# A change to a kernel

A Trainium2 kernel in raw Bass. Each change is traced through the code before it is run; then its result is given, and at the end why.

## The inputs

From the reference program:

~~~python
kernel_name = 'mk_xattn_ffn_d4_seqx_r8_3eec24'
~~~

The reference program's inputs, by name, type and shape:

~~~text
x: float32 [4, 256, 256]
ctx_2048: float32 [4, 1601, 256]
mask_BxS2_bk0: bool [4, 1601]
L0_ffn_gate_w: float32 [32, 256]
L0_ffn_w_gate_proj: float32 [32, 96, 256]
L0_ffn_w_up_proj: float32 [32, 96, 256]
L0_ffn_w_down_proj: float32 [32, 256, 96]
L1_xattn_decay: float32 []
L1_xattn_W_in: float32 [256, 256]
L1_xattn_b_in: float32 [256]
L1_xattn_W_out: float32 [256, 256]
L1_xattn_b_out: float32 [256]
L1_xattn_gamma: float32 [256]
L1_xattn_beta: float32 [256]
L1_ffn_gate_w: float32 [8, 256]
L1_ffn_router_bias: float32 [8]
L1_ffn_W1: float32 [8, 256, 176]
L1_ffn_W3: float32 [8, 256, 176]
L1_ffn_W2: float32 [8, 176, 256]
L1_ffn_sw1: float32 [352, 256]
L1_ffn_sw3: float32 [352, 256]
L1_ffn_sw2: float32 [256, 352]
L2_xattn_wq: float32 [256, 2048]
L2_xattn_wk: float32 [256, 512]
L2_xattn_wv: float32 [256, 512]
L2_xattn_wo: float32 [2048, 256]
L2_xattn_wk_ctx: float32 [256, 512]
L2_xattn_wv_ctx: float32 [256, 512]
L2_xattn_q_norm_w: float32 [128]
L2_xattn_k_norm_w: float32 [128]
L2_ffn_Wr: float32 [256, 4]
L2_ffn_br: float32 [4]
L2_ffn_Wg: float32 [4, 256, 1024]
L2_ffn_Wu: float32 [4, 256, 1024]
L2_ffn_Wd: float32 [4, 1024, 256]
L3_xattn_Wq: float32 [256, 256]
L3_xattn_Wk: float32 [256, 256]
L3_xattn_Wv: float32 [256, 256]
L3_ffn_w_gate: float32 [1024, 256]
L3_ffn_w_up: float32 [1024, 256]
L3_ffn_w_down: float32 [256, 1024]
~~~

## The kernel

This version passes the check below. Parts that the changes do not touch are left out, as marked.

~~~python
from contextlib import ExitStack
import numpy as np
import concourse.bass as bass
from concourse import mybir
F32 = mybir.dt.float32
F32R = mybir.dt.float32r
BF16 = mybir.dt.bfloat16
F16 = mybir.dt.float16
I32 = mybir.dt.int32
U8 = mybir.dt.uint8
ACT = mybir.ActivationFunctionType
ALU = mybir.AluOpType
AX = mybir.AxisListType
P = 128
B, S, D = 4, 256, 256
# ... lines 16 to 44 left out
class Steps:
    def __init__(self, sem):
        self.sem, self.base, self.done, self.i, self.per = sem, 0, 0, None, 0
    def then(self, engine, instruction):
        instruction.then_inc(self.sem, 1)
        self.done += 1
        value = self.base + self.done
        engine.wait_ge(self.sem, value if self.i is None else self.i * self.per + value)
# ... lines 53 to 57 left out
def program(nc, t, out):
    with ExitStack() as stack:
# ... lines 60 to 76 left out
        ones = sb("ones", [P, P])
# ... lines 78 to 96 left out
        x_upd = sem("x_upd")
# ... lines 98 to 104 left out
        dve_steps = Steps(sem("dve_steps"))
        pool_steps = Steps(sem("pool_steps"))
        out_done = sem("out_done")
        NCONST = 8
        UPDATES = [NT, NT, NT, NT, 2 * B * KH * TB, NT, B * NG, NT]
        X_AT = [sum(UPDATES[:k]) for k in range(len(UPDATES) + 1)]
# ... lines 111 to 215 left out
        def l0x_vector(v):
            v.wait_ge(decay_sig, 1)
            v.wait_ge(consts, NCONST)
            dve_steps.then(v, v.tensor_tensor_scan(decay_geo[:, :], decay_k[:, 0:1].to_broadcast([P, M]),
                                                   ones[:, 0:1].to_broadcast([P, M]), 0.0, ALU.mult, ALU.add))
            dve_steps.then(v, v.tensor_reduce(decay_total[:, :], decay_geo[:, :], AX.X, ALU.add))
            with v.Fori(0, B // 2) as i:
                dve_steps.enter(i, 2 * (5 + 2 * TB))
                for s in range(2):
# ... lines 225 to 244 left out
                    for k in range(TB):
# ... lines 246 to 250 left out
                        v.scalar_tensor_tensor(row, bank(6 + k, D), l0_rec[:, k:k + 1], row,
                                               ALU.mult, ALU.add).then_inc(x_upd, 1)
# ... lines 253 to 284 left out
        def constants_pool(g):
# ... lines 286 to 290 left out
            g.memset(ones[:, :], 1.0).then_inc(consts, 1)
# ... lines 292 to 314 left out
        X_AT_RUN = {0: X_AT[1]}
        OUT_UPD = {0: X_AT[1] + HT, 1: X_AT[1] + 3 * HT, 2: X_AT[1] + 5 * HT, 3: X_AT[1] + 6 * HT}
        L1_UPD = {0: X_AT[1] + 2 * HT, 1: X_AT[1] + 4 * HT}
        assert OUT_UPD[3] == X_AT[4]
        NORMS = {0: [0], 1: [1], 2: [2, 3, 4], 3: [5, 6, 7]}
# ... lines 320 to 379 left out
        ATTENTION_NORMS = (NORMS[3][-1] + 1, NORMS[3][-1] + 2)
        HALF_CP = (2 * len(BLOCKS) + 2, 2 * len(BLOCKS) + 4)
        ATTENTION_STEP = {"stats": 5, "root": 5, "rows": 6, "turn0": 8, "turn1": 10}
        def attention_rows(v, hf):
            v.wait_ge(h_rs, ATTENTION_NORMS[hf] + 1)
            for n in half_tiles(hf):
                ins = v.tensor_scalar(xn[:, n, :], x[:, n, :], mv[:, n, 0:1], rstd[:, n:n + 1], ALU.subtract, ALU.mult)
            ins.then_inc(h_xn, 1)
# ... lines 388 to 408 left out
        def moe_sync(sp, run):
            sp.wait_ge(x_upd, X_AT_RUN[run[0]])
# ... lines 411 to 421 left out
        def norm_root(g, count, hf):
            g.wait_ge(h_ve, count + 1)
            cols = slice(hf * HT, (hf + 1) * HT)
            g.tensor_tensor(rstd[:, cols], veps[:, cols], half_power[:, 0:HT], ALU.pow).then_inc(h_rs, 1)
# ... lines 426 to 433 left out
        def moe_pool(g, run):
            norm_root(g, NORMS[run[0]][-1], 0)
# ... lines 436 to 438 left out
            for k in run:
                new = PREPARED_IN.get(k)
                for i in range(FIRST[k + 1] - FIRST[k]):
# ... lines 442 to 445 left out
                    if new is None:
                        if i == ATTENTION_STEP["root"]:
                            norm_root(g, ATTENTION_NORMS[0], 0)
                        continue
                    hf = BLOCKS[new][1]
                    if at_step("zroot", new, i):
                        norm_root(g, NORMS[new][0], hf)
# ... lines 453 to 457 left out
                    if at_step("yroot", new, i):
                        norm_root(g, NORMS[new][1], hf)
                    if at_step("root", new, i):
                        norm_root(g, NORMS[new][-1], hf)
# ... lines 462 to 485 left out
        def moe_scalar(act, run):
# ... lines 487 to 497 left out
            for k in run:
                new = PREPARED_IN.get(k)
                for i in range(FIRST[k + 1] - FIRST[k]):
# ... lines 501 to 511 left out
                    if new is None:
# ... lines 513 to 522 left out
        def norm_stats(v, rows, hf):
            tiles = half_tiles(hf)
            for n in tiles:
                ins = v.bn_stats(stats[:, n, :], rows(n))
            dve_steps.then(v, ins)
            for n in tiles:
                ins = v.bn_aggr(mv[:, n, :], stats[:, n, :])
            dve_steps.then(v, ins)
            cols = slice(hf * HT, (hf + 1) * HT)
            v.tensor_scalar(veps[:, cols], mv[:, cols, 1], LN_EPS, None, ALU.add).then_inc(h_ve, 1)
        def x_rows(n):
# ... lines 534 to 615 left out
        def add_out(v, k, part):
            v.wait_ge(e_T, 2 * k + part + 1)
            for n in half_tiles(BLOCKS[k][1])[2 * part:2 * part + 2]:
                v.tensor_tensor(x[:, n, :], bank(AUX, D, (n % 2) * D), x[:, n, :], ALU.add).then_inc(x_upd, 1)
# ... lines 620 to 634 left out
        def second_attention(v, new, i):
            hf = BLOCKS[new][1]
            tiles = half_tiles(hf)
            if at_step("z", new, i):
                v.wait_ge(x_upd, OUT_UPD[new - 2])
                norm_stats(v, x_rows, hf)
# ... lines 641 to 647 left out
            if at_step("ystats", new, i):
                v.wait_ge(l1_yd, hf + 1)
                norm_stats(v, y_rows, hf)
# ... lines 651 to 655 left out
            if at_step("add", new, i):
                v.wait_ge(h_rs, NORMS[new][1] + 1)
                v.wait_ge(l1_betad, hf + 1)
                for n in tiles:
                    v.scalar_tensor_tensor(x[:, n, :], l1_y[:, n % HT, :], rstd[:, n:n + 1], x[:, n, :],
                                           ALU.mult, ALU.add).then_inc(x_upd, 1)
        def beside_vector(v, new, i):
# ... lines 663 to 665 left out
            if at_step("stats", new, i):
                if name == "L1":
                    v.wait_ge(x_upd, L1_UPD[hf])
                norm_stats(v, x_rows, hf)
# ... lines 670 to 680 left out
        def moe_vector(v, run):
            v.wait_ge(x_upd, X_AT_RUN[run[0]])
            norm_stats(v, x_rows, 0)
# ... lines 684 to 701 left out
            for k in run:
                new = PREPARED_IN.get(k)
                for i in range(FIRST[k + 1] - FIRST[k]):
# ... lines 705 to 714 left out
                    if new is not None:
                        beside_vector(v, new, i)
                    elif i == ATTENTION_STEP["stats"]:
                        v.wait_ge(x_upd, OUT_UPD[2])
                        norm_stats(v, x_rows, 0)
                    elif i == ATTENTION_STEP["rows"]:
                        attention_rows(v, 0)
# ... lines 722 to 724 left out
        def turn_rows(pe, k, c):
# ... lines 726 to 729 left out
            elif k in X_AT_RUN:
                pe.wait_ge(x_upd, X_AT_RUN[k])
            elif BLOCKS[k][0] == "L1":
                pe.wait_ge(x_upd, OUT_UPD[k - 2])
# ... lines 734 to 756 left out
        def turn_out(pe, k, part):
            pe.wait_ge(e_outd, 2 * (k + 1))
            if part:
                pe.wait_ge(x_upd, OUT_UPD[k] - 2)
# ... lines 761 to 768 left out
        def moe_tensor(pe, run):
            if run == RUN_A:
                pe.wait_ge(l1_land, 16 * 6)
                pe.wait_ge(x_upd, X_AT[1])
# ... lines 773 to 825 left out
            for k in run:
                new = PREPARED_IN.get(k)
                for i in range(FIRST[k + 1] - FIRST[k]):
# ... lines 829 to 840 left out
                    if new is None:
                        if i == ATTENTION_STEP["turn0"]:
                            pe.wait_ge(h_xn, len(BLOCKS) + 1)
                            pe.wait_ge(x_upd, OUT_UPD[2])
# ... lines 845 to 886 left out
        l2_qsq, l2_ksq = sb("l2_qsq", [P, U], F32, l2), sb("l2_ksq", [P, KG, 4], F32, l2)
        l2_mx4, l2_mx = sb("l2_mx4", [P, U, KG], F32, l2), sb("l2_mx", [P, U], F32, l2)
        l2_ones = sb("l2_ones", [P, P], F32R, l2)
        l2_wo = sb("l2_wo", [P, QH, D], F32, l2)
        l2_ra = sb("l2_ra", [P, TB, HD], F32, l2)
        l2_rb = sb("l2_rb", [P, TB, HD], F32, l2)
        l2_q = sb("l2_q", [P, TB, REP, HD], F32, l2)
        l2_qa = sb("l2_qa", [P, TB, REP, HD], F32, l2)
        l2_qb = sb("l2_qb", [P, TB, REP, HD], F32, l2)
        l2_xb = sb("l2_xb", [P, DC, S], F32, l2)
        l2_ctx = sb("l2_ctx", [P, DC, M], F32, l2)
        l2_w = sb("l2_w", [P, DC, 4 * HD + REP * HD], F32, l2)
        l2_kraw = [sb(f"l2_kraw{n}", [P, 4, HD], F32, l2) for n in range(2)]
        l2_kn = [sb(f"l2_kn{n}", [P, 4, HD], F32, l2) for n in range(2)]
        l2_vhi, l2_vlo, l2_kThi, l2_kTlo, l2_qThi, l2_qTlo, l2_m = zip(l2_slot(0), slot1)
        l2.close()
        l2_oland = sem("l2_oland")
        (l2_cland, l2_wland, l2_pland, l2_proj, l2_qc, l2_kvc, l2_vl, l2_ksqd, l2_kmsd, l2_krsd, l2_qmsd, l2_qrsd,
         l2_knd, l2_kxd, l2_qnd, l2_kT, l2_kTh, l2_kTl, l2_qT, l2_qTh, l2_qTl, l2_near, l2_far, l2_top, l2_mT, l2_md, l2_s, l2_e,
         l2_lo, l2_accd, l2_pv, l2_sum, l2_inv, l2_o, l2_y) = (sem(n) for n in (
             "l2_cland l2_wland l2_pland l2_proj l2_qc l2_kvc l2_vl l2_ksqd l2_kmsd l2_krsd l2_qmsd l2_qrsd "
             "l2_knd l2_kxd l2_qnd l2_kT l2_kTh l2_kTl l2_qT l2_qTh l2_qTl l2_near l2_far l2_top l2_mT l2_md l2_s l2_e "
             "l2_lo l2_accd l2_pv l2_sum l2_inv l2_o l2_y").split())
        STEPS = [(k, j) for k in range(TB) for j in range(MC + k + 1)]
        NS = len(STEPS)
        TILE_END = [max(c for c in range(NS) if STEPS[c][0] == k) for k in range(TB)]
        NPROJ = TB + KC
        NQC = 1 + REP
        Q_AT, KV_AT = 0, TB
        GROUPS = [3, 0, 1, 2]
        CHUNKS = [j for q in GROUPS for j in range(4 * q, min(4 * q + 4, KC))]
        CHUNK_AT = [CHUNKS.index(j) for j in range(KC)]
        GROUP_END = [max(CHUNK_AT[4 * q:4 * q + 4]) + 1 for q in range(KG)]
        QT_AT = [8, 9]
        KSQ_AT = {3: 5, 0: 9, 1: 13, 2: 17}
        KN_AT = {3: 8}
        KT_AT = {3: 10, 0: 12, 1: 16, 2: 19}
        SEARCH_AT = {11: [(0, 3, 0, 1)], 12: [(0, 3, 1, 1)], 13: [(0, 3, 2, 2)], 14: [(0, 0, 0, 1)], 15: [(0, 0, 1, 1)],
                     16: [(0, 0, 2, 2)], 17: [(0, 1, 0, 2)], 18: [(0, 1, 2, 2)], 19: [(1, 3, 0, 2)], 20: [(0, 2, 0, 2)],
                     21: [(0, 2, 2, 2)], 22: [(1, 3, 2, 2)], 23: [(1, 0, 0, 2)], 24: [(1, 0, 2, 2)], 25: [(1, 1, 0, 2)],
                     26: [(1, 1, 2, 2)], 27: [(1, 2, 0, 2)], 28: [(1, 2, 2, 2)]}
        TOP_AT = 22
# ... lines 929 to 935 stand in the diff
            return [(k, h, q) for k, q, first, n in SEARCH_AT.get(c, []) for h in range(first, first + n)]
        SEARCH = [piece for c in range(NS) for piece in max_pieces(c)]
        NM = len(SEARCH)
        assert NM == U * KG
        SEARCHED = [max(i for i in range(NM) if SEARCH[i][0] == k) + 1 for k in range(TB)]
        def group_place(j):
            return GROUPS.index(j // 4)
        SHARED = []
        for c in range(NS):
            if c < NPROJ:
                SHARED.append(("project", c))
            SHARED += [("search", SEARCH.index(piece)) for piece in max_pieces(c)]
        def shared_bank(slot, kind, i):
            return 5 + (slot * len(SHARED) + SHARED.index((kind, i))) % 2
        def piece_cols(k, q):
            a, z = q * BANK, min(q * BANK + BANK, M + (k + 1) * P)
            return a, z + (z - a) % 2
        def key_cols(j):
            return (j * P, chunk_rows(j)) if j < MC else (M + (j - MC) * P, P)
        def need(engine, semaphore, count):
            if not (isinstance(count, int) and count <= 0):
                engine.wait_ge(semaphore, count)
        def ahead(c, by, g, n):
            return (g, c + by) if c + by < NS else (n, c + by - NS)
        def l2_turns(engine, turn, steps=None):
            turn(None, 1, 0)
            turn(0, 0, 1)
            with engine.Fori(0, TURNS // 2 - 1) as i:
                if steps:
                    steps.enter(i, 2 * L2_DVE_STEPS)
                for s in (1, 0):
                    g = i * 2 + (2 - s)
                    turn(g, s, i * 2 + (3 - s))
            if steps:
                steps.leave(TURNS // 2 - 1)
            turn(TURNS - 1, 1, None)
        def l2x_sync(sp):
            def head_weights(b, h):
                sp.wait_ge(l2_proj, (b * KH + h) * NPROJ)
                sp.dma_start(l2_w[:, :, :], t["L2_w_qkv"][bass.ds(h, 1)].rearrange("o p c n -> p (o c) n")).then_inc(l2_wland, 16)
            for b in range(B):
                need(sp, l2_proj, b * (KH * NPROJ))
                sp.dma_start(l2_ctx[:, :, :], t["ctx_T"][b]).then_inc(l2_cland, 16)
                if b == 0:
                    sp.dma_start(l2_w[:, :, :], t["L2_w_qkv"][0]).then_inc(l2_wland, 16)
                sp.wait_ge(h_cp, HALF_CP[b // (B // 2)])
                sp.dma_start(l2_xb[:, :, :], xT[:, :, b * S:(b + 1) * S]).then_inc(l2_cland, 16)
                if b == 0:
                    sp.wait_ge(x_upd, X_AT[4])
                    for dst, name in ((l2_cos, "rope_cos"), (l2_sin, "rope_sin"), (l2_kwc, "L2_kwc")):
                        sp.dma_start(dst[...], t[name]).then_inc(l2_pland, 16)
                    for dst, name in ((l2_qw, "L2_qw"), (l2_kw, "L2_kw")):
                        sp.dma_start(dst[:, :], t[name].to_broadcast([P, HD])).then_inc(l2_pland, 16)
                    sp.dma_start(l2_wo[:, :, :], t["L2_wo"]).then_inc(l2_oland, 16)
                    rows = t["x"].rearrange("b s d -> (b s) d")
                    sp.dma_start(s_in[0:NTOK, :], rows).then_inc(s_pland, 16)
                    sp.dma_start(s_in[NTOK:TILES2 * P, :], rows[0:TILES2 * P - NTOK, :]).then_inc(s_pland, 16)
                    with sp.Fori(1, KH) as h:
                        head_weights(b, h)
                else:
# ... lines 996 to 1001 stand in the diff
        def l2x_pool(g_):
            def sums(g, c):
                k, j = STEPS[c]
                if j == 0:
                    return
                r = key_cols(j)[1]
                if j == 1:
                    need(g_, l2_sum, g * TB + (k - 1))
                g_.wait_ge(l2_e, g * (2 * NS) + 2 * (c + 1))
                first = l2_p[(c - 1) % 3] if j == 1 else l2_acc[k]
                if j > 1:
                    g_.wait_ge(l2_accd, g * NS + c)
                g_.tensor_tensor(l2_acc[k][0:r, :], first[0:r, :], l2_p[c % 3][0:r, :], ALU.add)\
                    .then_inc(l2_accd, 2 if j == 1 else 1)
# ... lines 1016 to 1021 stand in the diff
                        continue
                    if c == 2:
                        g_.wait_ge(l2_qmsd, n + 1)
                        g_.tensor_tensor(l2_qrs[:, :], l2_qms[:, :], half_power[:, 0:U], ALU.pow).then_inc(l2_qrsd, 1)
                    for place, q in enumerate(GROUPS):
                        if c == KSQ_AT[q]:
                            nb = min(4, KC - 4 * q)
                            g_.wait_ge(l2_kmsd, n * KG + (place + 1))
                            g_.tensor_tensor(l2_krs[:, q, 0:nb], l2_kms[:, q, 0:nb], half_power[:, 0:nb], ALU.pow).then_inc(l2_krsd, 1)
                            g_.wait_ge(l2_krsd, n * KG + (place + 1))
                            g_.tensor_tensor(l2_kn[place % 2][:, 0:nb, :], l2_kraw[place % 2][:, 0:nb, :],
                                             l2_krs[:, q, 0:nb].unsqueeze(2).to_broadcast([P, nb, HD]), ALU.mult)\
                                .then_inc(l2_knd, 1)
            l2_turns(g_, turn)
        def l2x_scalar(act):
            act.preload_act_table(ACT.Exp)
            act.wait_ge(l2_pland, 16 * 5)
            act.wait_ge(later_consts, 5)
            def exp(g, c):
                k, j = STEPS[c]
                r = key_cols(j)[1]
                act.wait_ge(l2_s, g * NS + (c + 1))
                last = c - 3 if c >= 3 else NS - 2 + c if c < 2 else NS - 3
                done = (g * NS + last if c >= 3 else g * NS + (last - NS)) + 1
                need(act, l2_pv, done)
                need(act, l2_accd, done)
                src = bank(c % 3)[0:r, :]
                act.activation(l2_phi[c % 3][0:r, :], src, ACT.Exp).then_inc(l2_e, 1)
                act.activation(l2_p[c % 3][0:r, :], src, ACT.Exp).then_inc(l2_e, 1)
            def products(g, k):
                act.wait_ge(l2_pv, g * NS + (TILE_END[k] + 1))
                need(act, l2_y, (g * TB + k - TB + 1) * 2)
                act.activation(l2_oT[k][:, :], bank(3 + k), ACT.Copy).then_inc(l2_o, 1)
            def turn(g, slot, n):
                new = 1 - slot
                for c in range(NS):
                    if n is not None and c < TB:
                        act.wait_ge(l2_proj, n * NPROJ + (c + 1))
                        need(act, l2_qT, n * TB)
                        need(act, l2_qnd, n)
                        src = bank(shared_bank(new, "project", c))
                        act.activation(l2_q[:, c, :, :], src, ACT.Copy).then_inc(l2_qc, 1)
                        for h in range(REP):
                            act.activation(l2_qa[:, c, h, :], src[:, h * HD:(h + 1) * HD], ACT.Square,
                                           accum_out=l2_qsq[:, c * REP + h:c * REP + h + 1]).then_inc(l2_qc, 1)
                    elif n is not None and c < NPROJ:
                        j = CHUNKS[c - TB]
                        place = group_place(j)
                        r = key_cols(j)[1]
                        act.wait_ge(l2_proj, n * NPROJ + (c + 1))
                        if j % 4 == 0:
                            need(act, l2_knd, n * KG + (place - 1))
# ... lines 1074 to 1080 stand in the diff
                    if at is not None:
                        exp(at, step)
                    if g is not None and c == PV_AT[0]:
                        products(g, 0)
                    if g is not None and c == PV_AT[1] and not (isinstance(g, int) and g == 0):
                        products(g - 1, 1)
                    if n is None:
                        continue
                    for place, q in enumerate(GROUPS):
                        nb = min(4, KC - 4 * q)
                        if c == KSQ_AT[q]:
                            act.wait_ge(l2_kvc, n * (2 * KC) + 2 * GROUP_END[q])
                            need(act, l2_kT, n * KG + (place - 1))
                            for j in range(nb):
                                act.activation(l2_kn[place % 2][:, j, :], l2_kraw[place % 2][:, j, :], ACT.Square,
                                               accum_out=l2_ksq[:, q, j:j + 1]).then_inc(l2_ksqd, 1)
                    for place, q in enumerate(GROUPS):
                        if c == KT_AT[q]:
                            act.wait_ge(l2_kT, n * KG + (place + 1))
                            a, z = q * BANK, min(q * BANK + BANK, M)
                            ins = act.activation(l2_kThi[new][:, a:z], bank(7, z - a), ACT.Copy, scale=l2_kwc[:, 0:1])
                            if q == KG - 1:
                                ins = act.activation(l2_kThi[new][:, M:MX], bank(7, S, M - a), ACT.Copy)
                            ins.then_inc(l2_kTh, 1)
                    for k in range(TB):
                        if c == QT_AT[k]:
                            act.wait_ge(l2_qT, n * TB + (k + 1))
                            act.activation(l2_qThi[new][:, k, :], bank(7), ACT.Copy).then_inc(l2_qTh, 1)
            l2_turns(act, turn)
# ... lines 1110 to 1121 stand in the diff
                for k in range(TB):
                    v.tensor_tensor(own[:, k, 0:hh], l2_cos[:, k, :], w[:, 0:hh], ALU.mult)
                    v.tensor_tensor(own[:, k, hh:HD], l2_cos[:, k, :], w[:, hh:HD], ALU.mult)
                    v.scalar_tensor_tensor(other[:, k, 0:hh], l2_sin[:, k, :], -1.0, w[:, hh:HD], ALU.mult, ALU.mult)
                    ins = v.tensor_tensor(other[:, k, hh:HD], l2_sin[:, k, :], w[:, 0:hh], ALU.mult)
            dve_steps.then(v, ins)
            own, other = (r[:, :, :].unsqueeze(2).to_broadcast([P, TB, REP, HD]) for r in rope_q)
            def rest(g, c):
                k, j = STEPS[c]
                r = key_cols(j)[1]
                v.wait_ge(l2_e, g * (2 * NS) + 2 * (c + 1))
                v.tensor_tensor(l2_plo[c % 3][0:r, :], l2_p[c % 3][0:r, :], l2_phi[c % 3][0:r, :].bitcast(F32), ALU.subtract)\
                    .then_inc(l2_lo, 1)
            def inverse(g, k):
                v.wait_ge(l2_sum, g * TB + (k + 1))
                v.reciprocal(l2_rec[k][:, :], bank(7, REP)).then_inc(l2_inv, 1)
            def add_out(g, k, half):
                if half == 0:
                    v.wait_ge(l2_inv, g * TB + (k + 1))
                v.wait_ge(l2_y, (g * TB + k) * 2 + (half + 1))
                row = x[:, bass.ds((g // KH) * TB + k, 1), :].rearrange("p o d -> p (o d)")
                for i in range(REP // 2):
                    h = half * (REP // 2) + i
                    ins = v.scalar_tensor_tensor(row, bank(7, D, i * D), l2_rec[k][:, h:h + 1], row, ALU.mult, ALU.add)
                    if i == 0:
                        dve_steps.then(v, ins)
                ins.then_inc(x_upd, 1)
            def tops(g, k):
                v.wait_ge(l2_far, g * NM + SEARCHED[k])
                v.tensor_reduce(l2_mx[:, k * REP:(k + 1) * REP], l2_mx4[:, k * REP:(k + 1) * REP, :], AX.X, ALU.max)\
                    .then_inc(l2_top, 1)
            def shifts(g, slot, k):
                v.wait_ge(l2_mT, g * TB + (k + 1))
                v.scalar_tensor_tensor(l2_m[slot][0:REP, k, :].rearrange("h (a n) -> h a n", a=REP),
                                       bank(7, P)[0:REP, :].unsqueeze(1).to_broadcast([REP, REP, P]), -1.0,
                                       ident[0:REP, 0:REP].unsqueeze(2).to_broadcast([REP, REP, P]), ALU.mult, ALU.mult)\
                    .then_inc(l2_md, 1)
            def prepare(c, slot, n):
                if TB <= c < NPROJ:
                    j = CHUNKS[c - TB]
                    r = key_cols(j)[1]
                    v.wait_ge(l2_kvc, n * (2 * KC) + 2 * (CHUNK_AT[j] + 1))
# ... lines 1164 to 1177 left out
                if c == 4:
                    v.tensor_tensor(l2_qb[:, :, :, 0:hh], l2_q[:, :, :, hh:HD], other[:, :, :, 0:hh], ALU.mult)
                    dve_steps.then(v, v.tensor_tensor(l2_qb[:, :, :, hh:HD], l2_q[:, :, :, 0:hh], other[:, :, :, hh:HD], ALU.mult))
                if c == 5:
                    dve_steps.then(v, v.tensor_tensor(l2_qb[:, :, :, :], l2_qa[:, :, :, :], l2_qb[:, :, :, :], ALU.add))
                if c == 6:
                    v.wait_ge(l2_qrsd, n + 1)
                    v.tensor_tensor(l2_q[:, :, :, :].rearrange("p k r n -> p (k r) n"),
                                    l2_qb[:, :, :, :].rearrange("p k r n -> p (k r) n"),
                                    l2_qrs[:, :].unsqueeze(2).to_broadcast([P, U, HD]), ALU.mult).then_inc(l2_qnd, 1)
                for k in range(TB):
                    if c == QT_AT[k]:
                        v.wait_ge(l2_qTh, n * TB + (k + 1))
                        v.tensor_tensor(l2_qTlo[slot][:, k, :], bank(7), l2_qThi[slot][:, k, :].bitcast(F32), ALU.subtract)\
                            .then_inc(l2_qTl, 1)
                for q in GROUPS:
                    nb = min(4, KC - 4 * q)
                    if c == KSQ_AT[q]:
                        v.wait_ge(l2_ksqd, n * KC + GROUP_END[q])
                        v.tensor_scalar(l2_kms[:, q, 0:nb], l2_ksq[:, q, 0:nb], 1.0 / HD, RMS_EPS, ALU.mult, ALU.add)\
                            .then_inc(l2_kmsd, 1)
                for place, q in enumerate(GROUPS):
                    nb = min(4, KC - 4 * q)
                    kn = l2_kn[place % 2]
                    if q == KG - 1 and c == KN_AT[q]:
                        v.wait_ge(l2_knd, n * KG + (place + 1))
                        kx = kn[:, nb - TB:nb, :]
                        v.tensor_tensor(l2_ra[:, :, :], kx, rope_k[0][:, :, :], ALU.mult)
                        v.tensor_tensor(l2_rb[:, :, 0:hh], kx[:, :, hh:HD], rope_k[1][:, :, 0:hh], ALU.mult)
                        dve_steps.then(v, v.tensor_tensor(l2_rb[:, :, hh:HD], kx[:, :, 0:hh], rope_k[1][:, :, hh:HD], ALU.mult))
                        v.tensor_tensor(kx, l2_ra[:, :, :], l2_rb[:, :, :], ALU.add).then_inc(l2_kxd, 1)
                    if c == KT_AT[q]:
                        v.wait_ge(l2_kTh, n * KG + (place + 1))
                        a, z = q * BANK, min(q * BANK + BANK, M)
                        ins = v.scalar_tensor_tensor(l2_kTlo[slot][:, a:z], bank(7, z - a), l2_kwc[:, 0:1],
                                                     l2_kThi[slot][:, a:z].bitcast(F32), ALU.mult, ALU.subtract)
                        if q == KG - 1:
                            ins = v.tensor_tensor(l2_kTlo[slot][:, M:MX], bank(7, S, M - a), l2_kThi[slot][:, M:MX].bitcast(F32),
                                                  ALU.subtract)
                        ins.then_inc(l2_kTl, 1)
            def turn(g, slot, n):
                for c in range(NS):
# ... lines 1220 to 1225 stand in the diff
                            tops(n, 0)
                        if c == M_AT:
                            shifts(n, 1 - slot, 0)
                    if g is not None:
                        if c == 0:
                            tops(g, 1)
                        if c == M1_AT:
                            shifts(g, slot, 1)
                        for k, turns_ago in ((0, 0), (1, 1)):
                            if isinstance(g, int) and g < turns_ago:
                                continue
                            if c == SUM_AT[k]:
                                inverse(g - turns_ago, k)
                            for half in range(2):
                                if c == Y_AT[k][half]:
                                    add_out(g - turns_ago, k, half)
            l2_turns(v, turn, dve_steps)
            inverse(TURNS - 1, 1)
            for half in range(2):
                add_out(TURNS - 1, 1, half)
        def l2x_tensor(pe):
            def scores(g, slot, c):
                k, j = STEPS[c]
                a, r = key_cols(j)
                even = r + r % 2
                if j == 0:
                    pe.wait_ge(l2_md, g * TB + (k + 1))
                if k == 0:
                    pe.wait_ge(l2_kTl, g * KG + (group_place(j) + 1))
                last = c - 3 if c >= 3 else NS - 2 + c if c < 2 else NS - 3
                need(pe, l2_e, (g * (2 * NS) + 2 * (last + 1)) if c >= 3 else g * (2 * NS) + 2 * (last - NS + 1))
                dst = bank(c % 3)[0:even, :]
                keys = slice(a, a + even)
                if j == MC + k:
                    pe.matmul(dst, identb[:, :], causal_T[:, :, :].rearrange("p h n -> p (h n)"), start=True, stop=False)
                pe.matmul(dst, l2_ones[:, 0:even], l2_m[slot][:, k, :], start=(j < MC + k), stop=False)
                three(pe, dst, (l2_kThi[slot][:, keys], l2_kTlo[slot][:, keys]),
                      (l2_qThi[slot][:, k, :], l2_qTlo[slot][:, k, :]), False, True).then_inc(l2_s, 1)
            def values(g, slot, c):
                k, j = STEPS[c]
                r = key_cols(j)[1]
                pe.wait_ge(l2_e, g * (2 * NS) + (2 * c + 1))
# ... lines 1268 to 1276 left out
            def sums(g, k):
                pe.wait_ge(l2_accd, g * NS + (TILE_END[k] + 1))
                if k == 1:
                    pe.wait_ge(x_upd, g * (2 * TB) + (X_AT[4] + 2))
                for h in range(REP):
                    mm = pe.matmul(bank(7, 1, h), l2_acc[k][:, h * P:(h + 1) * P], ones[:, 0:1], start=True, stop=True)
                mm.then_inc(l2_sum, 1)
            def output(g, k, half):
# ... lines 1285 to 1288 left out
                else:
                    pe.wait_ge(x_upd, (g * TB + k) * 2 + (X_AT[4] + 1))
# ... lines 1291 to 1360 left out
                            mm = pe.transpose(bank(7, r, a - q * BANK), l2_kn[place % 2][0:r, j % 4, :], ident[0:r, 0:r])
                        mm.then_inc(l2_kT, 1)
            def turn(g, slot, n):
                for c in range(NS):
                    pieces = max_pieces(c) if n is not None else []
                    if n is not None:
                        project(c, 1 - slot, n)
                    for piece in pieces[0:1]:
                        search(1 - slot, n, *piece)
                    at, step = ahead(c, 3, g, n)
                    if at is not None:
                        scores(at, slot if c + 3 < NS else 1 - slot, step)
                    if g is not None:
                        values(g, slot, c)
                    for piece in pieces[1:]:
                        search(1 - slot, n, *piece)
                    if g is not None:
                        later = not isinstance(g, int) or g >= 1
                        if c == SUM_AT[1] and later:
                            sums(g - 1, 1)
                        for half in range(2):
                            if c == Y_AT[1][half] and later:
                                output(g - 1, 1, half)
                        if c == M1_AT:
                            if later:
                                pe.wait_ge(x_upd, g * (2 * TB) + X_AT[4])
                            maxima(g, 1)
                        if c == SUM_AT[0]:
                            if n is not None:
                                pe.wait_ge(l2_kTl, (n + 1) * KG)
                            sums(g, 0)
                    if c == M_AT and n is not None:
                        if g is not None:
                            pe.wait_ge(l2_inv, g * TB + 1)
                        else:
                            pe.wait_ge(l2_kTl, (n + 1) * KG)
                        maxima(n, 0)
                    if g is not None:
                        for half in range(2):
                            if c == Y_AT[0][half]:
                                if n is not None and half == 0:
                                    pe.wait_ge(l2_md, n * TB + 1)
# ... lines 1403 to 1409 stand in the diff
            l2_turns(pe, turn)
            sums(TURNS - 1, 1)
            for half in range(2):
                output(TURNS - 1, 1, half)
        L2_DVE_STEPS = 2 * TB + 3 + 1
        ln_top = norm_plan()
        top = ExitStack()
        s_xs = sb("s_xs", [P, TILES2, D], F32, top)
        s_wd = sb("s_wd", [P, E2, F2 // P, D], F32, top)
        s_g = [sb(f"s_g{n}", [P, F2], F32, top) for n in range(2)]
        s_h = [sb(f"s_h{n}", [P, F2], F32, top) for n in range(2)]
        s_hT = [sb(f"s_hT{n}", [P, F2 // P, P], F32, top) for n in range(2)]
        s_yg = sb("s_yg", [P, NT, D], F32, top)
        s_rw = sb("s_rw", [P, DC, E2], F32, top)
        s_rb = sb("s_rb", [P, E2], F32, top)
        s_log, s_a, s_eq = (sb(f"s_{n}", [P, NT, E2], F32, top) for n in ("log", "a", "eq"))
        s_max, s_sum, s_w, s_posf = (sb(f"s_{n}", [P, NT], F32, top) for n in ("max", "sum", "w", "posf"))
        s_tie = sb("s_tie", [P, NT, E2, E2], F32, top)
        s_cnt = sb("s_cnt", [P, NT, E2], F32, top)
        s_hot, s_incl, s_over, s_slot = (sb(f"s_{n}", [P, E2, NT], F32, top) for n in ("hot", "incl", "over", "slot"))
        s_tiles, s_end, s_start = (sb(f"s_{n}", [P, E2], F32, top) for n in ("tiles", "end", "start"))
        s_pos = sb("s_pos", [P, NT], I32, top)
        s_past = sb("s_past", [1, TILES2, E2 - 1], F32, top)
        s_eidf, s_eid = sb("s_eidf", [1, TILES2], F32, top), sb("s_eid", [1, TILES2], I32, top)
        sb("s_pad", [P, S_PAD], F32, top)
        s_wg = sb("s_wg", [P, E2, DC, F2], F32, top)
        s_wu = sb("s_wu", [P, E2, DC, F2], F32, top)
        s_xT = sb("s_xT", [P, DC, TILES2 * P], F32, top)
        top.close()
        SX = [(0, 2), (2, TILES2)]
        s_xland = sems("s_xland", len(SX))
        (s_guland, s_dland, s_routing, s_routed, s_exp, s_scat, s_hd, s_yd, s_yland, s_got, ff_xTp, ff_xTd, ff_gu, ff_gd, ff_hTp,
         ff_hTd, ff_dn) = (sem(n) for n in (
             "s_guland s_dland s_routing s_routed s_exp s_scat s_hd s_yd s_yland s_got ff_xTp ff_xTd ff_gu ff_gd ff_hTp "
             "ff_hTd ff_dn").split())
        HF = F2 // 2
        def top_constants(g):
            pool_steps.then(g, g.memset(s_before[:, :], -1.0))
            g.affine_select(out=s_before[:, :], in_=s_before[:, :], compare_op=ALU.is_ge, fill=0.0,
                            base=0, pattern=[[-1, P]], channel_multiplier=1).then_inc(later_consts, 1)
            pool_steps.then(g, g.memset(s_keep[:, :, :], 1.0))
            g.memset(s_keep[:, :, 0:1], 0.0).then_inc(later_consts, 1)
# ... lines 1452 to 1454 left out
        def top_sync(sp):
# ... lines 1456 to 1462 left out
            sp.wait_ge(x_upd, X_AT[5])
# ... lines 1464 to 1505 left out
        def top_vector(v):
            v.wait_ge(x_upd, X_AT[5])
# ... lines 1508 to 1537 left out
            dve_steps.then(v, v.tensor_tensor_scan(s_end[:, :], ones[:, 0:E2], s_tiles[:, :], 0.0, ALU.mult, ALU.add))
# ... lines 1539 to 1568 left out
        def combine(v):
            v.wait_ge(s_got, 16 * NT)
            for n in range(NT):
                v.scalar_tensor_tensor(x[:, n, :], s_yg[:, n, :], s_w[:, n:n + 1], x[:, n, :], ALU.mult, ALU.add).then_inc(x_upd, 1)
        def top_tensor(pe):
            pe.wait_ge(x_upd, X_AT[5])
# ... lines 1575 to 1584 left out
            pe.matmul(bank(6, E2 * NT), ones[:, :], s_incl[:, :, :].rearrange(flat), start=False, stop=True)
            pe.matmul(bank(6, E2, E2 * NT), ones[:, :], s_incl[:, :, NT - 1:NT].rearrange(flat), start=True, stop=True)\
# ... lines 1587 to 1751 left out
        def first_vector(v):
# ... lines 1753 to 1771 left out
            for t in range(MC):
# ... lines 1773 to 1775 left out
                if t == COMBINE_AT:
                    combine(v)
                    v.wait_ge(x_upd, X_AT[6])
# ... lines 1779 to 1790 left out
        def first_pool(g):
            g.wait_ge(x_upd, X_AT[6])
# ... lines 1793 to 1844 left out
        def l3x_sync(sp):
            for b in range(B):
# ... lines 1847 to 1856 left out
                if b == 0:
                    sp.wait_ge(x_upd, X_AT[6])
# ... lines 1859 to 1862 left out
        def l3x_pool(g):
# ... lines 1864 to 1872 left out
            def pair(b, i, new, last):
                places = [m for m, _ in l3_tiles(last)] if new is not None else []
# ... lines 1875 to 1883 left out
                if last and new is not None:
# ... lines 1885 to 1897 left out
        def l3x_vector(v):
# ... lines 1899 to 1939 left out
            def add_out(b, i, a):
# ... lines 1941 to 1948 left out
                v.tensor_tensor(row, row, l3_y[:, :, :, :].rearrange("p k h d -> p k (h d)"), ALU.add).then_inc(x_upd, 1)
            def pair(b, i, new, last):
                proj_at, pair_at, turn_at = BESIDE
                for c in range(C3):
# ... lines 1953 to 1956 left out
                    for m, context in l3_tiles(last) if new is not None else []:
# ... lines 1958 to 1967 left out
        def l3x_tensor(pe):
# ... lines 1969 to 1982 left out
            def turn(b, new, i, m):
                k = i * PT + (new * N3 + m)
                pe.wait_ge(l3_pd, k + 1)
                if m in (0, 2):
                    pe.wait_ge(x_upd, i * 2 + (b * NG + m // 2 + X_AT[6]))
# ... lines 1988 to 2012 left out
            def out(b, i, a, new, last):
                pe.wait_ge(l3_od, i * 2 + (b * NG + a + 1))
                if new is not None:
                    pe.wait_ge(l3_Td, i * PT + (new * N3 + min(2 * a + 2, len(l3_tiles(last)))))
                elif a == 1:
                    pe.wait_ge(x_upd, i * 2 + (b * NG + a + X_AT[6]))
                else:
                    pe.wait_ge(x_upd, i * 2 + (b * NG + X_AT[6]))
# ... lines 2021 to 2023 left out
            def pair(b, i, new, last):
                proj_at, pair_at, turn_at = BESIDE
                for c in range(C3):
# ... lines 2027 to 2035 left out
                    for m, context in l3_tiles(last) if new is not None else []:
# ... lines 2037 to 2040 left out
                    if last and new is not None and c + 2 >= C3:
# ... lines 2042 to 2066 left out
        ROOTS = ATTENTION_NORMS[-1] + 1
# ... lines 2068 to 2106 left out
        def f3_early(v, i, half):
            if (i, half) == (0, 0):
                v.wait_ge(x_upd, X_AT[6] + (B - 1) * NG)
# ... lines 2110 to 2137 left out
        def f3_beside(pe, i, c):
            if (i, c) == (1, 4):
                pe.wait_ge(f3_wsumd, 3)
                pe.matmul(bank(6, 3), ones[:, :], f3_wsum[:, :], start=True, stop=True).then_inc(f3_wtot, 1)
# ... lines 2142 to 2151 left out
        def l3f_sync(sp):
# ... lines 2153 to 2155 left out
            for b in range(B):
                sp.wait_ge(x_upd, X_AT[7] + (b + 1) * TB)
# ... lines 2158 to 2161 left out
        def l3f_vector(v):
# ... lines 2163 to 2176 left out
            def add_rows(n):
                v.wait_ge(ff_dn, TILES2 + n + 1)
                v.scalar_tensor_tensor(x[:, n, :], bank(6 + n % 2, D), f3_hd[:, n:n + 1], x[:, n, :], ALU.mult, ALU.add)\
                    .then_inc(x_upd, 1)
            v.wait_ge(x_upd, X_AT[7])
# ... lines 2182 to 2192 left out
        def l3f_scalar(act):
            act.preload_act_table(ACT.Silu)
            act.wait_ge(x_upd, X_AT[7])
# ... lines 2196 to 2211 left out
        def l3f_tensor(pe):
# ... lines 2213 to 2217 left out
                    need(pe, f3_hread, 2 * (n - 1) + a + 1)
                    for w, at in ((gate, 0), (up, 2)):
                        for c in range(DC):
                            mm = pe.matmul(bank(at + a), f3_xT[:, c, n * P:(n + 1) * P], w[:, c, a * FH:(a + 1) * FH],
                                           start=(c == 0), stop=(c == DC - 1))
                    mm.then_inc(ff_gu, 1)
            pe.wait_ge(l3_e, B * NP * C3)
            pe.wait_ge(f3_wqd, 3)
            gate_up3(0)
            for n in range(NT):
                if n + 1 < NT:
                    gate_up3(n + 1)
                pe.wait_ge(f3_hqd, n + 1)
                for a in range(2):
                    need(pe, ff_hTd, 2 * (TILES2 + n - 1) + a + 1)
                    for c in range(FC // 2):
                        at = a * FC // 2 + c
                        mm = pe.transpose(bank(4 + a, P, c * P), f3_hq[n % 2][:, at * P:(at + 1) * P], ident[:, :])
                    mm.then_inc(ff_hTp, 1)
                if n == 1:
                    pe.wait_ge(ff_xTd, TILES2 + B)
                need(pe, x_upd, X_AT[7] + n - 1)
                for c in range(FC):
                    if c % (FC // 2) == 0:
                        pe.wait_ge(ff_hTd, 2 * (TILES2 + n) + c // (FC // 2) + 1)
                    mm = pe.matmul(bank(6 + n % 2, D), f3_hT[n % 2][:, c, :], down[:, c, :], start=(c == 0), stop=(c == FC - 1))
                mm.then_inc(ff_dn, 1)
                if n == 0:
                    pe.wait_ge(f3_xqd, 2)
                    f3_turn(pe, B - 1, 7)
        block = stack.enter_context(nc.Block())
        @block.sync
        def _(sp):
            sp.dma_start(x[:, :, :], t["x"].rearrange("b (k p) d -> p (b k) d", p=P)).then_inc(x_land, 16)
            l0x_sync(sp)
            moe_sync(sp, RUN_A)
            l2x_sync(sp)
            top_sync(sp)
            l3x_sync(sp)
            l3f_sync(sp)
        @block.gpsimd
        def _(g):
# ... lines 2260 to 2266 stand in the diff
            norm_pool(g, ln_top)
            top_pool(g)
            l3x_pool(g)
            l3f_pool(g)
        @block.scalar
        def _(act):
            parameters_scalar(act)
            norm_scalar(act, ln_l0x)
            l0x_scalar(act)
            moe_scalar(act, RUN_A)
            l2x_scalar(act)
            norm_scalar(act, ln_top)
            top_scalar(act)
            l3x_scalar(act)
            l3f_scalar(act)
        @block.vector
        def _(v):
            v.wait_ge(x_land, 16)
            norm_vector(v, ln_l0x, x)
            l0x_vector(v)
            moe_vector(v, RUN_A)
            l2x_vector(v)
            top_vector(v)
            l3x_vector(v)
            l3f_vector(v)
        @block.tensor
        def _(pe):
            pe.wait_ge(consts, NCONST)
            norm_tensor(pe, ln_l0x)
            l0x_tensor(pe)
            moe_tensor(pe, RUN_A)
            l2x_tensor(pe)
            top_tensor(pe)
            l3x_tensor(pe)
            l3f_tensor(pe)
def kernel(**inputs):
    import numpy as _np
    import ml_dtypes as _ml
    import concourse.bacc as _bacc
    from concourse import mybir as _mybir
    from concourse.bass_utils import run_bass_kernel_spmd as _run
    a = {k: _np.asarray(v) for k, v in inputs.items()}
# ... lines 2309 to 2319 left out
        which = _np.where(rows < experts * hidden, rows // hidden, experts)
# ... lines 2321 to 2392 left out
~~~

## The check

Each version is built for the chip and then run in the instruction-level simulator with its race detector on. The run must end, and the outputs must be finite and agree with the reference within bounds. A version can fail by a data race, a semaphore race, a deadlock, NaN or inf, wrong values, a read of memory that it has not written, or a refusal by the build. The simulator fills memory that was never written with NaN and refuses most reads of bytes that still belong to an earlier tile.

## Change 1, to the kernel above

~~~diff
--- before.py
+++ after.py
@@ -929,7 +929,7 @@
         M_AT = 24
         M1_AT = 6
         PV_AT = [TILE_END[0] + 2, 1]
-        SECOND_HALF_AT = 20
+        SECOND_HALF_AT = (12, 12, 15, 20)
         SUM_AT = [21, 1]
         Y_AT = [(26, 28), (3, 5)]
         def max_pieces(c):
@@ -996,6 +996,7 @@
                     with sp.Fori(0, KH) as h:
                         head_weights(b, h)
         def l2_clear(g):
+            g.wait_ge(x_upd, X_AT[4])
             for s in range(2):
                 pool_steps.then(g, g.memset(l2_m[s][:, :, :].bitcast(F32), 0.0))
             g.memset(l2_kraw[0][:, :, :], 0.0).then_inc(later_consts, 1)
@@ -1016,6 +1017,8 @@
             def turn(g, slot, n):
                 for c in range(NS):
                     at, step = ahead(c, 1, g, n)
+                    if g is None and c == SECOND_HALF_AT[1]:
+                        norm_root(g_, ATTENTION_NORMS[1], 1)
                     if at is not None:
                         sums(at, step)
                     if n is None:
@@ -1074,7 +1077,7 @@
                         kv = bank(shared_bank(new, "project", c), 2 * HD)
                         act.activation(l2_kraw[place % 2][0:r, j % 4, :], kv[0:r, 0:HD], ACT.Copy).then_inc(l2_kvc, 1)
                         act.activation(l2_vhi[new][0:r, j, :], kv[0:r, HD:2 * HD], ACT.Copy).then_inc(l2_kvc, 1)
-                    if g is None and c == SECOND_HALF_AT:
+                    if g is None and c == SECOND_HALF_AT[3]:
                         for d in range(DC):
                             attention_copy(act, 1, d, 3 + d)
                     at, step = ahead(c, 2, g, n)
@@ -1110,12 +1113,10 @@
             products(TURNS - 1, 1)
         def l2x_vector(v):
             v.wait_ge(x_upd, X_AT[4])
-            norm_stats(v, x_rows, 1)
-            dve_steps.then(v, v.tensor_copy(l2_ones[:, :], ones[:, :]))
+            v.tensor_copy(l2_ones[:, :], ones[:, :])
             for s in range(2):
                 v.memset(l2_kThi[s][:, MX:MX + 1].bitcast(F32), 0.0)
             v.wait_ge(later_consts, 5)
-            attention_rows(v, 1)
             v.wait_ge(l2_pland, 16 * 5)
             hh = HD // 2
             for (own, other), w in ((rope_q, l2_qw), (rope_k, l2_kw)):
@@ -1220,6 +1221,10 @@
                     at, step = ahead(c, 1, g, n)
                     if at is not None:
                         rest(at, step)
+                    if g is None and c == SECOND_HALF_AT[0]:
+                        norm_stats(v, x_rows, 1)
+                    if g is None and c == SECOND_HALF_AT[2]:
+                        attention_rows(v, 1)
                     if n is not None:
                         prepare(c, 1 - slot, n)
                         if c == TOP_AT:
@@ -1403,7 +1408,7 @@
                                 output(g, 0, half)
                     if n is not None:
                         prepare(c, 1 - slot, n)
-                    if g is None and c == SECOND_HALF_AT:
+                    if g is None and c == SECOND_HALF_AT[3]:
                         pe.wait_ge(h_xn, len(BLOCKS) + 2)
                         for d in range(DC):
                             attention_turn(pe, 1, d, 3 + d)
@@ -2260,7 +2265,6 @@
             constants_pool(g)
             norm_pool(g, ln_l0x)
             moe_pool(g, RUN_A)
-            norm_root(g, ATTENTION_NORMS[1], 1)
             l2_clear(g)
             top_constants(g)
             l2x_pool(g)
~~~

### Trace

1. The diff, in order.
- `SECOND_HALF_AT` becomes the tuple `(12, 12, 15, 20)`.
- `l2_clear` gains `g.wait_ge(x_upd, X_AT[4])` before the memsets of `l2_m` and `l2_kraw[0]`.
- The pool's `turn` gains `norm_root(g_, ATTENTION_NORMS[1], 1)` at c = 12 (reads `veps`, writes `rstd`, waits `h_ve`, increments `h_rs`).
- ScalarE tests `[3]`, which is 20, as before.
- The head of `l2x_vector` loses `norm_stats`, `attention_rows` and the step on the copy into `l2_ones`.
- The vector `turn` gains `norm_stats(v, x_rows, 1)` at c = 12 and `attention_rows(v, 1)` at c = 15.
- TensorE tests `[3]`, again 20.
- The pool block loses its early `norm_root`.

2. Tuple uses. The two old comparisons of `c == SECOND_HALF_AT` that are printed, in ScalarE and TensorE, both now index `[3]`. An unconverted comparison with a tuple would be silently false, but none is printed. Names: inside the pool's `turn(g, slot, n)` the engine is `g_`, and the new line passes `g_`. In the vector turn the engine is `v`. Both resolve.

3. How often do the new blocks run? `l2_turns` calls `turn(None, 1, 0)` once, outside the Fori. Every other call has g = 0, a loop expression or TURNS - 1. So `g is None` holds once per engine. `SEARCH_AT` reaches c = 28 and `assert NM == U * KG` needs all its pieces, so NS is at least 29 and steps 12, 15 and 20 all exist. The pool line stands before `if n is None: continue`, and n is 0 anyway.

4. Does `l2_clear` still wait for the old owners of the `l2_m` bytes? Before, the pool waited `h_ve` >= ATTENTION_NORMS[1] + 1, raised by VectorE after its own `v.wait_ge(x_upd, X_AT[4])`. That block is now gone from the front, and the new line waits `x_upd` at X_AT[4] directly. By `assert OUT_UPD[3] == X_AT[4]` this is the last MoE addition to x. The only things lost are the statistics themselves, which do not touch `l2_m` or `l2_kraw`. The old path gave no completion of TensorE or ScalarE beyond that same count. The added wait closes this.

5. Can that wait hang? The X_AT[4] increments come from VectorE's `l0x_vector` and its MoE part. The pool's moe_pool work precedes `l2_clear` in its stream, so nothing VectorE needs from the pool in the MoE part is behind the wait. VectorE then waits `later_consts` 5, which the pool supplies after `x_upd`. No cycle.

6. `l2_ones` without its step. The writer is `v.tensor_copy(l2_ones, ones)`; the reader is `pe.matmul(dst, l2_ones[:, 0:even], ...)` in `scores`, behind `pe.wait_ge(l2_md, ...)` at j = 0. `l2_md` is incremented by `shifts` on VectorE, far later in the same stream. Between them stands `dve_steps.then(v, ins)` after the rope products, then many more such waits. VectorE is a strict FIFO by the Trainium skill (TensorE page on queue depths); the last-of-a-group increment carries the earlier ones. The next VectorE instructions, memsets of `l2_kThi` and the rope products, read no `l2_ones`. The only consumer, the matmul in `scores`, waits on `l2_md`, whose increment is on a later VectorE instruction and so carries the copy.

7. The `dve_steps` arithmetic. `then` increments and waits for base + done, with `self.i` None in the prologue. Before: two steps in `norm_stats` and one for the copy, ahead of the turns. Now: two inside `turn(None, ...)`, none for the copy. All lie before `steps.enter(i, 2 * L2_DVE_STEPS)`. The loop body holds exactly the old steps, because g is never None there, so 2 * TB + 3 + 1 = 8 per turn still fits. The bodies of `enter` and `leave` are left out; nothing printed makes them depend on how many steps came first.

8. The chain at c = 12. VectorE: `rest` is skipped (ahead(12, 1, None, 0) gives None); `norm_stats` runs bn_stats, step, bn_aggr, step, then the add into `veps` with `h_ve` + 1. The x rows of half 1 were written before X_AT[4], which `l2x_vector` still waits for at its head. The pool at c = 12 waits `h_ve` and writes `rstd` for half 1. VectorE at c = 15 waits `h_rs` >= ATTENTION_NORMS[1] + 1, writes `xn` and increments `h_xn`. Producers and counts match: both norms are still issued in order after half 0.

9. Is there a cycle through the pool? Its earlier work is c = 2 (`l2_qmsd`), c = 5 (`l2_kmsd` place 1) and c = 9 (place 2), all raised by VectorE steps before 12: `KSQ_AT` has q = 3 at 5 and q = 0 at 9. VectorE before 12 needs `l2_qrsd` at c = 6, and `l2_knd` 1 at c = 8, from pool steps 2 and 5. So each reaches 12 independently. At 13 VectorE raises `l2_kmsd` after `l2_ksqd` from ScalarE; the pool, past its root, takes it. VectorE at 15 needs only the root of pool step 12. No loop.

10. Is there a cycle through TensorE and ScalarE? TensorE waits `h_xn` at c = 20, and VectorE supplies it at 15. VectorE up to 15 consumes projections, query transposes 8 and 9, key groups at 10 and 12, and searches of steps 11 to 14. TensorE issues those by those steps in its own turn, before 20. ScalarE copies banks 3 and 4 only at c = 20, after its work at 19. The middle of `prepare` (1164 to 1177) and TensorE's `prepare` are left out, but the printed schedule places VectorE five steps ahead of the waiting point.

11. Do later accesses collide with moved ones? Moved reads of x half 1 in `norm_stats` and `attention_rows` precede every l2 `add_out`, all on VectorE and in later turns. `xn` half 1 is read by `attention_turn` at 20, as before, so its bytes already had to survive amid l2 traffic. `stats`, `mv`, `veps` and `rstd` now live past the loads and ScalarE writes of early l2 buffers. Their allocations are left out, and an overlap cannot be shown from the printed lines. `rstd` and `mv` half 1 have no other writer in this turn. `half_power` is read by the pool all through the turn.

12. The xT path. ScalarE's copies of half 1 raise `h_cp` to HALF_CP[1], needed by SP only at b = 2. The b = 0 load needs HALF_CP[0]. Head weights for later turns wait on `l2_proj`, so SP does not block the prologue turn.

13. Operands. The power runs on GpSimd over SBUF tiles, and bn_stats reads SBUF x; both are the same instructions as before, with no PSUM for GpSimd.

14. Weighing. No fault found. The riskiest new access is `attention_rows(v, 1)` reading `rstd` in the middle of the turn, closed by `v.wait_ge(h_rs, ATTENTION_NORMS[hf] + 1)` against the pool's root at step 12. Next is the memset of `l2_m`, closed by the added `g.wait_ge(x_upd, X_AT[4])`. The remaining doubt is the unseen placement of the statistics buffers and the unseen part of `prepare`. The forecast is a pass.

Verdict before the run: it passes the check (chance of passing: 88 in 100).

### Result

The version passed the check. It also gave the right result on a Trainium2 chip.

## Why change 1 passed

A near version failed with a data race:

~~~text
RaceCondition: Single-core race (core 0)
WRITE(l2_m1) without proper synchronization with prior op READ(w_lo_d0) which is PE instruction #1914, but this WRITE is only synchronized with PE instructions through #1912.
Prior Instruction I-11558 :  PE Matmult out=[dt.float32@psum_set:[[4096, 128], [1, 512]]] in=[dt.float32r@e_hhi0_set:[[512, 128], [1, 512]], dt.float32r@w_lo_d0_set:[[256, 128], [1, 128]]] start_tensor_calc=False stop_tensor_calc=False tile_size=(128, 128) tile_position=(0, 0) 
Current Instruction I-1016 :  PL Memset wait:S[pool_steps]>=8 out=[dt.float32@l2_m1_set:[[1024, 128], [1, 1024]]] mode=Const constant=0  update:S[pool_steps]++1
~~~

From that version to this one:

~~~diff
--- before.py
+++ after.py
@@ -997,4 +997,5 @@
                         head_weights(b, h)
         def l2_clear(g):
+            g.wait_ge(x_upd, X_AT[4])
             for s in range(2):
                 pool_steps.then(g, g.memset(l2_m[s][:, :, :].bitcast(F32), 0.0))
~~~

The place most easily broken is the Pool memset of `l2_m` in `l2_clear`. Its bytes overlap an MoE weight buffer: the near version's message names `WRITE(l2_m1)` against `READ(w_lo_d0)` by PE matmult I-11558. That version lacks only `g.wait_ge(x_upd, X_AT[4])`. The memset I-1016 waits only `S[pool_steps]>=8`, a Pool-only count, and the Pool is synchronized with PE through #1912 while the read is #1914.

In the kernel before the change, `norm_root(g, ATTENTION_NORMS[1], 1)` stood ahead of `l2_clear`. Its wait on `h_ve` needed `norm_stats(v, x_rows, 1)`, which VectorE issued after its own `v.wait_ge(x_upd, X_AT[4])`. Moving both into the turn removed that indirect guard; the added line restores it directly. `assert OUT_UPD[3] == X_AT[4]` makes this the last MoE addition to x. `add_out` there waits for `e_T` before each `x_upd`, so the count likely follows the last weight reads; the PE line that raises `e_T` is left out.

The rule is from the message: a write by one engine needs synchronization with another engine's earlier read of the same bytes. The moved norm work stays ordered by `h_ve`, `h_rs` and `h_xn`. The clean simulator run and the right result on the chip are separate evidence.

The trace in hindsight. The forecast was right. Step 4 decided it: it saw that the removed `norm_root` carried a wait for the `l2_m` bytes and that the new line waits for the same count. The near run confirms that this line is needed.

Step 12 is false: "needed by SP only at b = 2". `sp.wait_ge(h_cp, HALF_CP[b // (B // 2)])` with B = 4 uses HALF_CP[1] at b = 2 and at b = 3. The conclusion stands.

Steps 9 and 10 rested on left-out lines: who raises `l2_qmsd`, and when TensorE issues its transposes and searches. Step 11 left the placement of `stats`, `mv`, `veps` and `rstd` open. The result settles both doubts of step 14 for this version: no hang and no reported overlap.

To carry over. When an instruction block moves later on a queue, list the waits it carried for the instructions behind it, and check that a memset reusing an earlier phase's SBUF bytes still waits for that phase's last readers.
